# A change to a kernel

A Trainium2 kernel in Tile. Each change is traced through the code before it is run; then its result is given, and at the end why.

## The inputs

The reference program's inputs, by name, type and shape:

~~~text
L0_attn_y_all: float32 [4, 2048, 256]
L0_attn_Wq: float32 [64, 256]
L0_attn_bq: float32 [64]
L0_attn_Wk: float32 [64, 256]
L0_attn_bk: float32 [64]
L0_attn_Wv: float32 [64, 256]
L0_attn_bv: float32 [64]
L0_attn_Wo: float32 [256, 64]
L0_attn_bo: float32 [256]
L0_ffn_weight: float32 [256, 256]
L0_ffn_bias: float32 [256]
L1_attn_W_Q: float32 [256, 256]
L1_attn_W_K: float32 [256, 256]
L1_attn_W_V: float32 [256, 256]
L1_attn_W_O: float32 [256, 256]
L1_ffn_W_r: float32 [256, 256]
L1_ffn_W_k: float32 [256, 256]
L1_ffn_W_v: float32 [256, 256]
L1_ffn_mu_r: float32 [256]
L1_ffn_mu_k: float32 [256]
~~~

## The kernel

This version passes the check below.

~~~python
from contextlib import ExitStack
import numpy as np
import concourse.bacc as bacc
import concourse.bass as bass
import concourse.tile as tile
from concourse import mybir
from concourse._compat import with_exitstack
from concourse.bass_utils import run_bass_kernel_spmd
from concourse.masks import make_causal_mask, make_identity
F32 = mybir.dt.float32
F16 = mybir.dt.float16
F32R = mybir.dt.float32r
BF16 = mybir.dt.bfloat16
FP8 = mybir.dt.float8e4
I32 = mybir.dt.int32
AF = mybir.ActivationFunctionType
ALU = mybir.AluOpType
AX = mybir.AxisListType
P = 128
C = 256
CK = C // P
BLK = 512
TT = BLK // P
D0 = 64
NH = 16
DK = 16
HG = 4
NG = NH // HG
SLOT = 32
LN_EPS = 1e-5
NEG = -1e30
W2, PT = 13, 6
@with_exitstack
def seq_kernel(
    ctx: ExitStack,
    tc: tile.TileContext,
    x_in: bass.AP,
    wqk0T: bass.AP,
    bqk0: bass.AP,
    wv0T: bass.AP,
    bv0: bass.AP,
    wo0T: bass.AP,
    bo0: bass.AP,
    wfT: bass.AP,
    bf: bass.AP,
    wqkv1T: bass.AP,
    wo1T: bass.AP,
    wrT: bass.AP,
    wkT: bass.AP,
    wvT: bass.AP,
    mu: bass.AP,
    cosd: bass.AP,
    sind: bass.AP,
    out: bass.AP,
):
    nc = tc.nc
    B, T, _ = x_in.shape
    NB = T // BLK
    PSUM = bass.MemoryType.PSUM
    const = ctx.enter_context(tc.tile_pool(name="const", bufs=1))
    kv = ctx.enter_context(tc.tile_pool(name="kv", bufs=NB + 1))
    work = ctx.enter_context(tc.tile_pool(name="work", bufs=2))
    small = ctx.enter_context(tc.tile_pool(name="small", bufs=4))
    ps = ctx.enter_context(tc.tile_pool(name="ps", bufs=7, space=PSUM))
    pav = ctx.enter_context(tc.tile_pool(name="pav", bufs=1, space=PSUM))
    ident = const.tile([P, P], F32, name="ident")
    make_identity(nc, ident)
    ident_b = const.tile([P, P], BF16, name="ident_b")
    make_identity(nc, ident_b)
    ident_h = const.tile([P, P], F16, name="ident_h")
    make_identity(nc, ident_h)
    mask_b = const.tile([P, P], BF16, name="mask_b")
    make_causal_mask(nc, mask_b, mask_val=NEG)
    maskT_b = const.tile([P, P], BF16, name="maskT_b")
    nc.gpsimd.memset(maskT_b, 0.0)
    nc.gpsimd.affine_select(
        out=maskT_b, in_=maskT_b, pattern=[[1, P]], compare_op=ALU.is_ge,
        fill=NEG, base=0, channel_multiplier=-1,
    )
    mhalf = const.tile([P, TT], F32, name="mhalf")
    nc.gpsimd.memset(mhalf, -0.5)
    def load_w(ap, name, cols):
        t = const.tile([P, CK, cols], F32, name=name)
        nc.sync.dma_start(t, ap.rearrange("(k p) n -> p k n", p=P))
        return t
    def load_row(ap, name, cols):
        t = const.tile([P, cols], F32, name=name)
        nc.sync.dma_start(t, ap.partition_broadcast(P))
        return t
    def load_x(b, qb):
        t = work.tile([P, TT, C], F32, tag="x", name=f"x_{b}_{qb}", bufs=4)
        nc.sync.dma_start(
            t, x_in[b, qb * BLK : (qb + 1) * BLK, :].rearrange("(t p) c -> p t c", p=P)
        )
        return t
    order = [(b, qb) for b in range(B) for qb in range(NB)]
    xs = {order[0]: load_x(*order[0])}
    wqk0 = load_w(wqk0T, "wqk0", 4 * D0)
    wv0 = load_w(wv0T, "wv0", D0)
    bqk = const.tile([P, 2], F32, name="bqk")
    nc.sync.dma_start(bqk, bqk0)
    bv_bc = load_row(bv0, "bv_bc", D0)
    bf_bc = load_row(bf, "bf_bc", C)
    wo0 = const.tile([D0 + 1, C + 1], F32, name="wo0")
    nc.gpsimd.memset(wo0, 0.0)
    nc.gpsimd.memset(wo0[D0 : D0 + 1, C : C + 1], 1.0)
    nc.sync.dma_start(wo0[:D0, :C], wo0T)
    nc.sync.dma_start(wo0[D0 : D0 + 1, :C], bo0.rearrange("(o c) -> o c", o=1))
    wqkv1 = load_w(wqkv1T, "wqkv1", 3 * C)
    wo1 = load_w(wo1T, "wo1", C)
    wr = load_w(wrT, "wr", C)
    wk = load_w(wkT, "wk", C)
    wv = load_w(wvT, "wv", C)
    mu_sb = const.tile([P, 2, CK], F32, name="mu_sb")
    nc.sync.dma_start(mu_sb, mu)
    omu_sb = const.tile([P, 2, CK], F32, name="omu_sb")
    nc.vector.tensor_scalar(omu_sb, mu_sb, -1.0, 1.0, ALU.mult, ALU.add)
    cos_sb = const.tile([P, T // P, DK // 2], F32, name="cos_sb")
    nc.sync.dma_start(cos_sb, cosd)
    sin_sb = const.tile([P, T // P, DK // 2], F32, name="sin_sb")
    nc.sync.dma_start(sin_sb, sind)
    nsin_sb = const.tile([P, T // P, DK // 2], F32, name="nsin_sb")
    nc.vector.tensor_scalar_mul(nsin_sb, sin_sb, -1.0)
    wf16 = const.tile([P, CK, C], F16, name="wf16")
    wcf, wce, wcm = (
        work.tile([P, CK * C], F32, tag="w2", name=f"wc{i}", bufs=W2) for i in range(3)
    )
    nc.sync.dma_start(
        wcf.rearrange("p (k n) -> p k n", k=CK), wfT.rearrange("(k p) n -> p k n", p=P)
    )
    nc.vector.tensor_scalar(wcf, wcf, 448.0, -448.0, ALU.min, ALU.max)
    nc.vector.tensor_scalar(
        wce.bitcast(I32), wcf.bitcast(I32), 0x7F800000, None, ALU.bitwise_and
    )
    nc.vector.tensor_scalar(wcm, wce, 2.0**-6, 1.5 * 2.0**20, ALU.max, ALU.mult)
    nc.vector.tensor_tensor(wcf, wcf, wcm, ALU.add)
    nc.vector.tensor_tensor(
        wf16.rearrange("p k n -> p (k n)"), wcf, wcm, ALU.subtract
    )
    pads = []
    for i in range(3):
        t = const.tile([P, TT, HG, SLOT], F32R, name=f"pad{i}")
        nc.gpsimd.memset(t.bitcast(F32), 0.0)
        pads.append(t)
    ones = const.tile([P, P], F32R, name="ones")
    nc.gpsimd.memset(ones.bitcast(F32), 0.0)
    for h in range(HG):
        nc.gpsimd.memset(ones[h * SLOT : h * SLOT + 2, :].bitcast(F32), 1.0)
    parts = []
    for src, name in ((ident_b, "ident_p"), (mask_b, "mask_p"), (maskT_b, "maskT_p")):
        t = const.tile([P, HG, P], BF16, name=name)
        for h in range(HG):
            for v in range(HG):
                nc.sync.dma_start(
                    t[h * SLOT : (h + 1) * SLOT, v, :], src[v * SLOT : (v + 1) * SLOT, :]
                )
        parts.append(t)
    ident_p, mask_p, maskT_p = parts
    live = [0]
    def bank(name, dtype=F32):
        cols = BLK * (2 if dtype == F16 else 1)
        return ps.tile([P, cols], dtype, tag="sc", name=name)
    def avbank(name):
        return pav.tile([P, BLK], F32, tag="av", name=name)
    def w2(name, dtype=F32):
        live[0] += 1
        return work.tile([P, BLK], dtype, tag="w2", name=name, bufs=W2)
    def w2n(name):
        return w2(name).rearrange("p (t c) -> p t c", t=2)
    def w2t(name):
        return w2(name).rearrange("p (k n) -> p k n", k=CK)
    def done(n):
        live[0] -= n
    def full(n, keep=2):
        return live[0] + n > W2 - keep
    HALF = BLK // 2
    def stats(x, hf, tag):
        mv = small.tile([P, 2, 2], F32, tag="mv", name=f"mv_{tag}_{hf}", bufs=6)
        for j in range(2):
            st = small.tile([P, 6], F32, tag="st", name=f"st_{tag}_{hf}_{j}")
            nc.vector.bn_stats(st, x[:, 2 * hf + j, :])
            nc.vector.bn_aggr(mv[:, j, :], st)
        v = small.tile([P, 2], F32, tag="v", name=f"v_{tag}_{hf}")
        nc.gpsimd.tensor_scalar(v, mv[:, :, 1], LN_EPS, None, ALU.add)
        y = small.tile([P, 2], F32, tag="y", name=f"y_{tag}_{hf}", bufs=6)
        nc.gpsimd.tensor_tensor(y, v, mhalf[:, :2], ALU.pow)
        return mv, y
    def normalize(x, hf, my, dst):
        mv, y = my
        for j in range(2):
            nc.vector.tensor_scalar(
                dst[:, j, :], x[:, 2 * hf + j, :], mv[:, j, 0:1], y[:, j : j + 1],
                ALU.subtract, ALU.mult, saturate=False,
            )
    def transpose(src, dst, name, copy):
        pt = bank(f"pt_{name}")
        for k in range(CK):
            for j in range(2):
                at = k * HALF + j * P
                nc.tensor.transpose(pt[:, at : at + P], src[:, j, k * P : (k + 1) * P], ident)
        copy(dst, pt.rearrange("p (k n) -> p k n", k=CK))
    def token_mm(dst, lhsT, w, t):
        for k in range(CK):
            nc.tensor.matmul(
                dst, lhsT[:, k, t * P : (t + 1) * P], w[:, k, :],
                start=(k == 0), stop=(k == CK - 1),
            )
    def normal_T(x, out_to, hf, tag):
        my = stats(x, hf, tag)
        yield 0.0
        while full(2):
            yield None
        xn = w2n(f"xn_{tag}_{hf}")
        normalize(x, hf, my, xn)
        yield 0.0
        if not out_to:
            out_to.append(w2t(f"xT_{tag}_{hf}"))
        transpose(xn, out_to[0], f"{tag}_{hf}", nc.scalar.copy)
        done(1)
        yield 0.6
    def shift_pads(nm, pad, heads):
        hi, lo = pad[:, :, :heads, 0], pad[:, :, :heads, 1]
        nc.vector.tensor_copy(hi, nm)
        nc.vector.tensor_tensor(lo, nm, hi.bitcast(F32), ALU.subtract)
    def shift_rows(pad, sh, name):
        pt = bank(f"pt_{name}")
        for t in range(TT):
            nc.tensor.transpose(
                pt[:, t * P : (t + 1) * P],
                pad[:, t, :, :].rearrange("p h s -> p (h s)").bitcast(F32), ident,
            )
        nc.scalar.copy(sh, pt)
    kT0, v0, q0, ctx0, flags = {}, {}, {}, {}, set()
    def a_in(b, qb, x, hf):
        tag = f"a0_{b}_{qb}"
        while hf and (b, qb, "a", 0) not in flags:
            yield None
        to = []
        yield from normal_T(x, to, hf, tag)
        xT = to[0]
        if hf == 0:
            while full(2):
                yield None
            kT0[qb] = kv.tile([P, BLK], F32R, tag="kT0", name=f"kT_{tag}", bufs=NB)
            v0[qb] = kv.tile([P, TT, D0 + 1], F32, tag="v0", name=f"v_{tag}", bufs=NB)
            nc.gpsimd.memset(v0[qb][:, :, D0 : D0 + 1], 1.0)
            q0[b, qb] = w2(f"qh_{tag}", F32R), w2(f"ql_{tag}", F32R)
        kT, va, (qh, ql) = kT0[qb], v0[qb], q0[b, qb]
        flags.add((b, qb, "a", hf))
        cols = slice(hf * HALF, (hf + 1) * HALF)
        pq = bank(f"pq_{tag}_{hf}")
        for i in range(2):
            for k in range(CK):
                nc.tensor.matmul(
                    pq[:, i * HALF : (i + 1) * HALF], wqk0[:, k, i * P : (i + 1) * P],
                    xT[:, k, :], start=(k == 0), stop=(k == CK - 1),
                )
        for i, hi, lo, r in ((0, qh, ql, slice(0, P)), (1, kT, kT, slice(D0, P))):
            src = pq[:, i * HALF : (i + 1) * HALF]
            nc.scalar.activation(hi[:, cols], src, AF.Identity, bias=bqk[:, i : i + 1])
            nc.vector.scalar_tensor_tensor(
                lo[r, cols], src[r, :], bqk[r, i : i + 1], hi[r, cols].bitcast(F32),
                ALU.add, ALU.subtract,
            )
        yield -1.8
        pv = bank(f"pv_{tag}_{hf}")
        for j in range(2):
            token_mm(pv[:, j * D0 : (j + 1) * D0], xT, wv0, j)
        done(1)
        nc.vector.tensor_tensor(
            va[:, 2 * hf : 2 * hf + 2, :D0],
            pv[:, : 2 * D0].rearrange("p (t d) -> p t d", t=2),
            bv_bc[:, None, :].to_broadcast([P, 2, D0]),
            ALU.add,
        )
        yield 0.9
        flags.add((b, qb, "in", hf))
    def a_mid(b, qb):
        tag = f"a0_{b}_{qb}"
        while (b, qb, "in", 0) not in flags or (b, qb, "in", 1) not in flags:
            yield None
        qh, ql = q0.pop((b, qb))
        mx = small.tile([P, TT, NB], F32, tag="mx0", name=f"mx_{tag}")
        for t in range(TT):
            for kb in range(qb + 1):
                sc = bank(f"m_{tag}_{t}_{kb}")
                w = BLK if kb < qb else (t + 1) * P
                for q in (qh, ql):
                    nc.tensor.matmul(
                        sc[:, :w], q[:, t * P : (t + 1) * P], kT0[kb][:, :w],
                        start=(q is qh), stop=(kb < qb and q is ql),
                    )
                if kb == qb:
                    nc.tensor.matmul(sc[:, w - P : w], ident_b, mask_b, start=False, stop=True)
                nc.vector.reduce_max(mx[:, t, kb : kb + 1], sc[:, :w], axis=AX.X)
                if kb % 2 or kb == qb:
                    yield -0.6 * (1 + kb % 2)
        nm = small.tile([P, TT], F32, tag="nm0", name=f"nm_{tag}")
        nc.vector.tensor_reduce(nm, mx[:, :, : qb + 1], AX.X, ALU.max, negate=True)
        shift_pads(nm[:, :, None], pads[2], 1)
        yield 0.0
        while full(3):
            yield None
        sh = w2(f"sh_{tag}", F32R)
        shift_rows(pads[2], sh, f"sh_{tag}")
        yield 0.5
        av = bank(f"av_{tag}")
        nkt = (qb + 1) * TT
        last = None
        for kt in range(nkt + 1):
            now = None
            if kt < nkt:
                while full(1):
                    yield None
                sc = bank(f"s_{tag}_{kt}")
                pT = w2(f"p_{tag}_{kt}")
                c0 = max(kt - qb * TT, 0) * P
                keys = kT0[kt // TT][:, (kt % TT) * P : (kt % TT + 1) * P]
                nc.tensor.matmul(sc[:, c0:], keys, qh[:, c0:], start=True, stop=False)
                nc.tensor.matmul(sc[:, c0:], keys, ql[:, c0:], start=False, stop=False)
                diag = kt >= qb * TT
                nc.tensor.matmul(sc[:, c0:], ones, sh[:, c0:], start=False, stop=not diag)
                if diag:
                    nc.tensor.matmul(
                        sc[:, c0 : c0 + P], ident_b, maskT_b, start=False, stop=True
                    )
                nc.scalar.activation(pT[:, c0:], sc[:, c0:], AF.Exp, scale=D0**-0.5)
                now = (kt, pT, c0)
            if last is not None:
                k, p, c = last
                nc.tensor.matmul(
                    av[: D0 + 1, c:], v0[k // TT][:, k % TT, :], p[:, c:],
                    start=(k == 0), stop=(k == nkt - 1),
                )
                done(1)
            last = now
            yield -1.7
        done(3)
        cx = w2(f"cx_{tag}")[: D0 + 1, :]
        nc.scalar.copy(cx, av[: D0 + 1, :])
        yield 0.0
        ctx0[b, qb] = cx
    def a_out(b, qb, x, hf):
        tag = f"a0_{b}_{qb}"
        while (b, qb) not in ctx0:
            yield None
        cx = ctx0[b, qb]
        t2 = slice(2 * hf, 2 * hf + 2)
        for t in range(2 * hf, 2 * hf + 2):
            o = bank(f"po_{tag}_{t}")
            nc.tensor.matmul(
                o[:, : C + 1], cx[:, t * P : (t + 1) * P], wo0, start=True, stop=True
            )
            rs = small.tile([P, 1], F32, tag="rs0", name=f"rs_{tag}_{t}")
            nc.vector.reciprocal(rs, o[:, C : C + 1])
            nc.vector.scalar_tensor_tensor(
                x[:, t, :], o[:, :C], rs, x[:, t, :], ALU.mult, ALU.add
            )
        if hf:
            done(1)
        my = stats(x, hf, f"f{tag}")
        yield 1.0
        q8 = work.tile([P, 2, C], FP8, tag="q8", name=f"q8_{tag}_{hf}", bufs=2)
        normalize(x, hf, my, q8)
        q16 = work.tile([P, 2, C], F16, tag="h16", name=f"q16_{tag}_{hf}", bufs=3)
        nc.gpsimd.tensor_copy(q16, q8)
        nc.gpsimd.tensor_tensor(
            x[:, t2, :], x[:, t2, :], bf_bc[:, None, :].to_broadcast([P, 2, C]), ALU.add
        )
        yield 0.0
        pt = bank(f"ptf_{tag}_{hf}", F16)
        for k in range(CK):
            for j in range(2):
                at = k * HALF + j * P
                nc.tensor.transpose(
                    pt[:, at : at + P], q16[:, j, k * P : (k + 1) * P], ident_h
                )
        qhT = work.tile([P, CK, HALF], F16, tag="h16", name=f"qhT_{tag}_{hf}", bufs=3)
        nc.vector.tensor_copy(qhT, pt[:, :BLK].rearrange("p (k n) -> p k n", k=CK))
        yield 0.5
        po = bank(f"pof_{tag}_{hf}")
        for j in range(2):
            token_mm(po[:, j * C : (j + 1) * C], qhT, wf16, j)
        oh = work.tile([P, 2 * C], F16, tag="h16", name=f"oh_{tag}_{hf}", bufs=3)
        nc.scalar.copy(oh, po)
        xf = x[:, t2, :].rearrange("p t c -> p (t c)")
        nc.gpsimd.tensor_tensor(xf, xf, oh, ALU.add)
        yield 0.6
        flags.add((b, qb, "A", hf))
    kT1, v1, q1, xT1, roped = {}, {}, {}, {}, {}
    VW = NH * (DK + 1) + SLOT - DK - 1
    H2 = DK // 2
    def b_in(b, qb, x, hf):
        while not open_for(b, qb, 6) or (b, qb, "A", hf) not in flags:
            yield None
        to = []
        yield from normal_T(x, to, hf, f"a1_{b}_{qb}")
        xT1[b, qb, hf] = to[0]
    def b_project(b, qb):
        tag = f"a1_{b}_{qb}"
        for t in range(TT):
            while not open_for(b, qb, 3) or (b, qb, t // 2) not in xT1 or full(2):
                yield None
            if t == 0:
                v1[b, qb] = kv.tile([P, TT, VW], F32, tag="v1", name=f"v_{tag}")
                nc.gpsimd.memset(v1[b, qb], 1.0)
            xT, va = xT1[b, qb, t // 2], v1[b, qb]
            it = qb * TT + t
            pq = bank(f"pq_{tag}_{t}")
            token_mm(pq, xT, wqkv1[:, :, : 2 * C], t % 2)
            qk = w2(f"qk_{tag}_{t}")
            nc.scalar.copy(qk, pq)
            qk2 = qk.rearrange("p (h z d) -> p h z d", z=2, d=H2)
            rb = w2(f"rb_{tag}_{t}", F32R)
            rbf = rb.bitcast(F32)
            rb2 = rbf.rearrange("p (h z d) -> p h z d", z=2, d=H2)
            for z, s in ((0, nsin_sb), (1, sin_sb)):
                nc.gpsimd.tensor_tensor(
                    rb2[:, :, z, :], qk2[:, :, 1 - z, :],
                    s[:, it : it + 1, :].to_broadcast([P, 2 * NH, H2]), ALU.mult,
                )
            qk3 = qk.rearrange("p (h d) -> p h d", d=H2)
            nc.gpsimd.tensor_tensor(
                qk3, qk3, cos_sb[:, it : it + 1, :].to_broadcast([P, 4 * NH, H2]), ALU.mult
            )
            nc.gpsimd.tensor_tensor(qk, qk, rbf, ALU.add)
            roped[b, qb, t] = count[0], qk, rb
            yield -1.8
            pv = bank(f"pv_{tag}_{t}")
            token_mm(pv[:, :C], xT, wqkv1[:, :, 2 * C :], t % 2)
            if t % 2:
                done(1)
            nc.scalar.copy(
                va[:, t, : NH * (DK + 1)].rearrange("p (h d) -> p h d", h=NH)[:, :, :DK],
                pv[:, :C].rearrange("p (h d) -> p h d", h=NH),
            )
            yield 0.9
    def b_halves(b, qb):
        tag = f"a1_{b}_{qb}"
        for t in range(TT):
            while (b, qb, t) not in roped or count[0] < roped[b, qb, t][0] + 2 or full(1, 1):
                yield None
            _, qk, kn = roped[b, qb, t]
            qd = w2(f"qd_{tag}_{t}")
            nc.gpsimd.tensor_copy(
                qd.rearrange("p (h z d) -> p h z d", z=2, d=DK),
                qk[:, :C].rearrange("p (h d) -> p h d", d=DK)[:, :, None, :]
                .to_broadcast([P, NH, 2, DK]),
            )
            kn2 = kn.rearrange("p (h z d) -> p h z d", z=2, d=DK)
            rk = qk[:, C:].rearrange("p (h d) -> p h d", d=DK)
            nc.scalar.copy(kn2[:, :, 0, :], rk)
            nc.vector.tensor_tensor(
                kn2[:, :, 1, :], rk, kn2[:, :, 0, :].bitcast(F32), ALU.subtract
            )
            done(1)
            roped[b, qb, t] = count[0], kn, qd, True
            yield 0.0
    def b_slots(b, qb):
        tag = f"a1_{b}_{qb}"
        for t in range(TT):
            while (
                not q_free(b, qb) or len(roped.get((b, qb, t), ())) < 4
                or count[0] < roped[b, qb, t][0] + 1
            ):
                yield None
            _, kn, qd, _ = roped.pop((b, qb, t))
            cols = slice(t * P, (t + 1) * P)
            if t == 0:
                kT1[b, qb] = kv.tile([P, NG, BLK], F32R, tag="kT1", name=f"kT_{tag}")
                q1[b, qb] = [
                    [
                        work.tile([P, 2, BLK], F32R, tag="qT1", name=f"q{n}_{tag}_{g}", bufs=6)
                        for n in "hl"
                    ]
                    for g in range(0, NG, 2)
                ]
            pk = bank(f"pk_{tag}_{t}")
            for g in range(NG):
                nc.tensor.transpose(
                    pk[:, g * P : (g + 1) * P], kn[:, g * P : (g + 1) * P].bitcast(F32), ident
                )
            nc.scalar.copy(kT1[b, qb][:, :, cols], pk.rearrange("p (g n) -> p g n", g=NG))
            pt = bank(f"pt_{tag}_{t}")
            for g in range(NG):
                nc.tensor.transpose(
                    pt[:, g * P : (g + 1) * P], qd[:, g * P : (g + 1) * P], ident
                )
            for g, (qh, ql) in enumerate(q1[b, qb]):
                src = pt[:, 2 * g * P : 2 * (g + 1) * P].rearrange("p (g n) -> p g n", g=2)
                nc.scalar.copy(qh[:, :, cols], src)
                nc.vector.tensor_tensor(
                    ql[:, :, cols], src, qh[:, :, cols].bitcast(F32), ALU.subtract
                )
            done(2)
            yield 1.0
    def maxima(b, qb, g, s, mx):
        t, kb = divmod(s, qb + 1)
        qh, ql = (q[:, g % 2, :] for q in q1[b, qb][g // 2])
        cols = slice(t * P, (t + 1) * P)
        w = BLK if kb < qb else (t + 1) * P
        scs = [bank(f"m_{b}_{qb}_{g}_{s}_{h}") for h in range(HG)]
        for q in (qh, ql):
            for h in range(HG):
                r = slice(h * SLOT, (h + 1) * SLOT)
                nc.tensor.matmul(
                    scs[h][:, :w], q[r, cols], kT1[b, kb][r, g, :w],
                    start=(q is qh), stop=(kb < qb and q is ql),
                )
        if kb == qb:
            for v in range(HG):
                for h in range(HG):
                    r = slice(h * SLOT, (h + 1) * SLOT)
                    nc.tensor.matmul(
                        scs[h][:, w - P + v * SLOT : w], ident_p[r, v, :],
                        mask_p[r, v, v * SLOT :], start=False, stop=(v == HG - 1),
                    )
        for h in range(HG):
            nc.vector.reduce_max(mx[:, t, h, kb : kb + 1], scs[h][:, :w], axis=AX.X)
    def scores(b, qb, g, kt, sh):
        qh, ql = (q[:, g % 2, :] for q in q1[b, qb][g // 2])
        c0 = max(kt - qb * TT, 0) * P
        kcols = slice((kt % TT) * P, (kt % TT + 1) * P)
        diag = kt >= qb * TT
        scs = [bank(f"s_{b}_{qb}_{g}_{kt}_{h}") for h in range(HG)]
        for i in range(3):
            for h in range(HG):
                r = slice(h * SLOT, (h + 1) * SLOT)
                nc.tensor.matmul(
                    scs[h][:, c0:],
                    ones[r, :] if i == 2 else kT1[b, kt // TT][r, g, kcols],
                    sh[r, c0:] if i == 2 else (qh, ql)[i][r, c0:],
                    start=(i == 0), stop=(i == 2 and not diag),
                )
        if diag:
            for v in range(HG):
                for h in range(HG):
                    r = slice(h * SLOT, (h + 1) * SLOT)
                    nc.tensor.matmul(
                        scs[h][:, c0 : c0 + (v + 1) * SLOT], ident_p[r, v, :],
                        maskT_p[r, v, : (v + 1) * SLOT], start=False, stop=(v == HG - 1),
                    )
        pTs = [
            work.tile([P, BLK], F32, tag="pT", name=f"p_{b}_{qb}_{g}_{kt}_{h}", bufs=PT)
            for h in range(HG)
        ]
        return scs, pTs, c0
    def exponentials(heads, scs, pTs, c0):
        for h in heads:
            nc.scalar.activation(
                pTs[h][:, c0:], scs[h][:, c0:], AF.Exp, scale=DK**-0.5
            )
    def weighted(b, qb, g, kt, av, pTs, c0):
        for h in range(HG):
            at = (g * HG + h) * (DK + 1)
            nc.tensor.matmul(
                av[h * SLOT : (h + 1) * SLOT, c0:],
                v1[b, kt // TT][:, kt % TT, at : at + SLOT],
                pTs[h][:, c0:],
                start=(kt == 0), stop=(kt == (qb + 1) * TT - 1),
            )
    def to_tokens(g, cs, cn, tag):
        pt = bank(f"pt_{tag}")
        for t in range(TT):
            nc.tensor.transpose(pt[:, t * P : (t + 1) * P], cs[:, t * P : (t + 1) * P], ident)
        nat = pt.rearrange("p (t h s) -> p t h s", t=TT, h=HG)
        rs = small.tile([P, TT, HG], F32, tag="rs1", name=f"rs_{tag}")
        nc.vector.reciprocal(rs, nat[:, :, :, DK])
        nc.vector.tensor_tensor(
            cn[:, :, g * HG * DK : (g + 1) * HG * DK].rearrange("p t (h d) -> p t h d", h=HG),
            nat[:, :, :, :DK],
            rs[:, :, :, None].to_broadcast([P, TT, HG, DK]),
            ALU.mult,
        )
    edges = {}
    def end_half(b, qb, x, cn, hf):
        tag = f"f1_{b}_{qb}_{hf}"
        while full(2):
            yield None
        cT = w2t(f"cT_{tag}")
        transpose(cn[:, 2 * hf : 2 * hf + 2, :], cT, f"c{tag}", nc.scalar.copy)
        yield 0.6
        po = bank(f"po_{tag}")
        for j in range(2):
            token_mm(po[:, j * C : (j + 1) * C], cT, wo1, j)
        done(1)
        xh = x[:, 2 * hf : 2 * hf + 2, :].rearrange("p t c -> p (t c)")
        nc.vector.tensor_tensor(xh, po, xh, ALU.add)
        yield 1.8
        xs_ = work.tile([P, CK, HALF + 1], F32, tag="xs", name=f"xs_{tag}", bufs=2)
        cur = xs_[:, :, 1:]
        yield from normal_T(x, [cur], hf, f"f1_{b}_{qb}")
        while hf and (b, qb, 0) not in edges:
            yield None
        if (qb, hf) == (0, 0):
            nc.gpsimd.memset(xs_[:, :, 0:1], 0.0)
        else:
            nc.gpsimd.tensor_copy(xs_[:, :, 0:1], edges.pop((b, qb - (1 - hf), 1 - hf)))
        edges[b, qb, hf] = small.tile([P, CK, 1], F32, tag="edge", name=f"edge_{tag}", bufs=3)
        nc.gpsimd.tensor_copy(edges[b, qb, hf], xs_[:, :, HALF : HALF + 1])
        while full(3) or (hf and (b, qb, "mid") not in flags):
            yield None
        mix = []
        for i in (1, 0):
            m = w2t(f"mix_{tag}_{i}")
            for k in range(CK):
                nc.scalar.activation(
                    m[:, k, :], xs_[:, k, :HALF], AF.Copy, scale=omu_sb[:, i, k : k + 1]
                )
                nc.vector.scalar_tensor_tensor(
                    m[:, k, :], cur[:, k, :], mu_sb[:, i, k : k + 1], m[:, k, :],
                    ALU.mult, ALU.add,
                )
            mix.append(m)
        xk, xr = mix
        yield 0.0
        pk = bank(f"pk_{tag}")
        for d in range(CK):
            for k in range(CK):
                nc.tensor.matmul(
                    pk[:, d * HALF : (d + 1) * HALF], wk[:, k, d * P : (d + 1) * P],
                    xk[:, k, :], start=(k == 0), stop=(k == CK - 1),
                )
        done(1)
        ka = w2(f"ka_{tag}")
        nc.scalar.activation(ka, pk, AF.Relu)
        nc.gpsimd.tensor_tensor(ka, ka, ka, ALU.mult)
        flags.add((b, qb, "mid"))
        yield -1.8
        pr = bank(f"pr_{tag}")
        for j in range(2):
            token_mm(pr[:, j * C : (j + 1) * C], xr, wr, j)
        done(1)
        sg = w2(f"sg_{tag}")
        nc.scalar.activation(sg, pr, AF.Sigmoid)
        yield 1.8
        po = bank(f"pw_{tag}")
        for j in range(2):
            token_mm(po[:, j * C : (j + 1) * C], ka.rearrange("p (k n) -> p k n", k=CK), wv, j)
        nc.vector.tensor_tensor(sg, po, sg, ALU.mult)
        nc.gpsimd.tensor_tensor(xh, xh, sg, ALU.add)
        done(2)
        t0 = qb * BLK + hf * HALF
        nc.sync.dma_start(
            out[b, t0 : t0 + HALF, :].rearrange("(t p) c -> p t c", p=P),
            x[:, 2 * hf : 2 * hf + 2, :],
        )
        yield 1.8
        flags.add((b, qb, "end", hf))
    N = len(order)
    W_B, W_END = 16, 20
    def w_a(i):
        return 20 + 9 * (order[i][1] + 1) if i < N else 0
    at = [-1, NG, 0, 1]
    count = [0]
    def open_for(b, qb, ahead):
        i, g, kt, n = at
        return order.index((b, qb)) <= i or g > 2 or (g + (kt + ahead) / n >= 2 and g > 0) or (
            n <= 4 and g + (kt + ahead) / n >= 2
        )
    def q_free(b, qb):
        return order.index((b, qb)) <= at[0] or at[1] > 1
    groups = [(i, b, qb, g) for i, (b, qb) in enumerate(order) for g in range(NG)]
    steps = [TT * (qb + 1) for _, b, qb, g in groups]
    shifts = {}
    def all_maxima():
        for G, (i, b, qb, g) in enumerate(groups):
            n = steps[G]
            lead = steps[max(G - 1, 0)]
            for s in range(n):
                yield G - 1 + (s + 1) / n - 2 / lead, i
                if s == 0:
                    mx = small.tile([P, TT, HG, NB], F32, tag="mx1", name=f"mx_{b}_{qb}_{g}")
                maxima(b, qb, g, s, mx)
            nm = small.tile([P, TT, HG], F32, tag="nm1", name=f"nm_{b}_{qb}_{g}")
            nc.vector.tensor_reduce(nm, mx[:, :, :, : qb + 1], AX.X, ALU.max, negate=True)
            shift_pads(nm, pads[G % 2], HG)
    def shift_of(G):
        i, b, qb, g = groups[G]
        shifts[G] = work.tile([P, BLK], F32R, tag="sh", name=f"sh_{b}_{qb}_{g}", bufs=2)
        shift_rows(pads[G % 2], shifts[G], f"sh_{b}_{qb}_{g}")
    def a_of(i):
        b, qb = order[i]
        if i > 0:
            xs[b, qb] = load_x(b, qb)
        x = xs[b, qb]
        return [a_out(b, qb, x, 0), a_out(b, qb, x, 1), a_mid(b, qb),
                a_in(b, qb, x, 0), a_in(b, qb, x, 1)]
    def b_of(i):
        b, qb = order[i]
        x = xs[b, qb]
        return [b_slots(b, qb), b_halves(b, qb), b_project(b, qb),
                b_in(b, qb, x, 0), b_in(b, qb, x, 1)]
    def end_of(i, cn):
        b, qb = order[i]
        x = xs[b, qb]
        return [end_half(b, qb, x, cn, 0), end_half(b, qb, x, cn, 1)]
    A, Bq, E = [], [], []
    a_next, b_done, credit, left = 0, -1, 0.0, 0.0
    used = {}
    def pull(lists, floor, once=True):
        nonlocal credit, left
        moved = True
        while moved:
            moved = False
            for gens in lists:
                for gen in list(gens):
                    if credit <= floor:
                        return
                    if once and used.get(id(gen)) == count[0]:
                        continue
                    try:
                        c = next(gen)
                    except StopIteration:
                        gens.remove(gen)
                        moved = True
                        continue
                    if c is None:
                        continue
                    moved = True
                    if c >= 0:
                        used[id(gen)] = count[0]
                    credit -= abs(c)
                    left -= abs(c)
    def refill(i):
        nonlocal a_next
        if not A and a_next < min(i + 3, N):
            A.extend(a_of(a_next))
            a_next += 1
    def force(lists):
        while lists[0]:
            n = sum(len(g) for g in lists)
            before_ = left
            pull(lists, -1e9, once=False)
            count[0] += 1
            assert n != sum(len(g) for g in lists) or before_ != left or waited()
            refill(at[0])
    stalled = [0]
    def waited():
        stalled[0] += 1
        return stalled[0] < 1000
    refill(-1)
    Bq.extend(b_of(0))
    at[0] = 0
    force([Bq, A])
    b_done = 0
    mq = all_maxima()
    due, need = next(mq)
    def run_maxima(position):
        nonlocal due, need, b_done
        while due is not None and due <= position + 1e-6:
            if need > b_done:
                force([Bq, A, E])
                b_done = need
            due, need = next(mq, (None, None))
    run_maxima(-1 + (steps[0] - 1) / steps[0])
    shift_of(0)
    last = None
    tail = None
    cns = {}
    for G, (i, b, qb, g) in enumerate(groups):
        n = steps[G]
        at[:] = i, g, 0, n
        if g == 0:
            cns[i] = work.tile([P, TT, C], F32, tag="cn", name=f"cn_{b}_{qb}", bufs=2)
            credit = 0.0
            left = W_END if i > 0 else 0.0
            if i + 1 < N:
                Bq.extend(b_of(i + 1))
                left += W_B
            left += w_a(i + 2)
        av = avbank(f"av_{b}_{qb}_{g}")
        for kt in range(n):
            at[2] = kt
            count[0] += 1
            if i > 0 and (g, kt) == (0, 2):
                E.extend(end_of(i - 1, cns.pop(i - 1)))
            refill(i)
            rate = max(left, 0.0) / max((NG - g) * n - kt - 1, 1)
            credit = min(credit + rate, rate + 2.0)
            scs, pTs, c0 = scores(b, qb, g, kt, shifts[G])
            now = (b, qb, g, kt, av, pTs, c0)
            exponentials((0, 1), scs, pTs, c0)
            if tail is not None:
                to_tokens(*tail)
                done(1)
                tail = None
            if last is not None:
                weighted(*last)
                if last[2] != g:
                    cs = w2(f"cs_{G - 1}")
                    nc.scalar.copy(cs, last[4])
                    tail = (last[2], cs, cns[i] if g > 0 else cns[i - 1], f"c_{G - 1}")
            exponentials((2, 3), scs, pTs, c0)
            last = now
            if kt == n - 1 and G + 1 < len(groups):
                shift_of(G + 1)
            run_maxima(G + kt / n)
            pull([Bq, E, A], 0.0)
        if g == NG - 1:
            force([E])
    weighted(*last)
    cs = w2("cs_last")
    nc.scalar.copy(cs, last[4])
    to_tokens(NG - 1, cs, cns[N - 1], "c_last")
    done(1)
    E.extend(end_of(N - 1, cns.pop(N - 1)))
    force([E])
    last_of = {}
    for ins in list(nc.cur_bb.bb.instructions):
        e = ins.engine
        if e in (
            mybir.EngineType.PE, mybir.EngineType.Activation, mybir.EngineType.DVE,
            mybir.EngineType.Pool,
        ):
            if e in last_of:
                tc.add_manual_dep(
                    ins, last_of[e].name,
                    mybir.DependencyInfo(
                        mybir.DependencyClass.NoSync, mybir.DependencyReason.DATA
                    ),
                    reason="program order",
                )
            last_of[e] = ins
def _rope_tables(T):
    theta = np.float32(1.0) / np.float32(10000.0) ** (
        np.arange(0, DK, 2, dtype=np.float32) / np.float32(DK)
    )
    ang = np.outer(np.arange(T, dtype=np.float32), theta.astype(np.float32))
    lay = lambda a: np.ascontiguousarray(
        a.astype(np.float32).reshape(T // P, P, DK // 2).transpose(1, 0, 2)
    )
    return lay(np.cos(ang)), lay(np.sin(ang))
def kernel(**inputs):
    a = {n: np.asarray(v) for n, v in inputs.items()}
    x = a["L0_attn_y_all"]
    B, T, _ = x.shape
    cos, sin = _rope_tables(T)
    def T_(*names):
        return np.concatenate([a[n].T for n in names], axis=1)
    cols = lambda v: v.reshape(CK, P).T
    given = {
        "x": x,
        "wqk0T": T_("L0_attn_Wq", "L0_attn_Wq", "L0_attn_Wk", "L0_attn_Wk"),
        "bqk0": np.stack(
            [np.concatenate([a[n], a[n]]) for n in ("L0_attn_bq", "L0_attn_bk")], axis=1
        ),
        "wv0T": T_("L0_attn_Wv"),
        "bv0": a["L0_attn_bv"],
        "wo0T": T_("L0_attn_Wo"),
        "bo0": a["L0_attn_bo"],
        "wfT": T_("L0_ffn_weight"),
        "bf": a["L0_ffn_bias"],
        "wqkv1T": T_("L1_attn_W_Q", "L1_attn_W_K", "L1_attn_W_V"),
        "wo1T": T_("L1_attn_W_O"),
        "wrT": T_("L1_ffn_W_r"),
        "wkT": T_("L1_ffn_W_k"),
        "wvT": T_("L1_ffn_W_v"),
        "mu": np.stack([cols(a["L1_ffn_mu_r"]), cols(a["L1_ffn_mu_k"])], axis=1),
        "cosd": cos,
        "sind": sin,
    }
    nc = bacc.Bacc("TRN2", target_bir_lowering=False, num_devices=1)
    arrays, args = {}, []
    for name, v in given.items():
        v = np.ascontiguousarray(v)
        arrays[f"in_{name}"] = v
        args.append(
            nc.dram_tensor(
                f"in_{name}", v.shape, mybir.dt.from_np(v.dtype), kind="ExternalInput"
            ).ap()
        )
    args.append(nc.dram_tensor("out_y", (B, T, C), F32, kind="ExternalOutput").ap())
    with tile.TileContext(nc) as tc:
        seq_kernel(tc, *args)
    r = run_bass_kernel_spmd(nc, [arrays], core_ids=[0])
    return r.results[0]["out_y"]
~~~

## The check

Each version is built for the chip and then run in the instruction-level simulator with its race detector on. The run must end, and the outputs must be finite and agree with the reference within bounds. A version can fail by a data race, a semaphore race, a deadlock, NaN or inf, wrong values, a read of memory that it has not written, or a refusal by the build. The simulator fills memory that was never written with NaN and refuses most reads of bytes that still belong to an earlier tile. Tile gives a tile its slot at its first write; tiles of one tag take their slots in the order in which the code first writes them, while other ready work may be reordered; a deadlock over slots is found when the kernel is built. The race detector takes semaphore waits and drains, with what follows from them, as order. Queue order serves between TensorE's matmuls and transposes, except in the row-tile case below; on another engine it does not order a compute instruction's write after an earlier compute instruction's read, whatever the distance. It also counts as data races, when nothing orders them, two engines on one PSUM bank and 32-partition quadrant, reads included; two matmuls from different row tiles of one tiling mode into one bank and quadrant; and two Pool instructions in which different Q7 cores both read or both write the same 16 partitions, the cores being counted from each operand's start partition. A wait on an engine's compute instruction covers its earlier compute instructions. Most reads of SBUF or PSUM bytes last written under another tensor's name are refused, padding included.

## Change 1, to the kernel above

~~~diff
--- before.py
+++ after.py
@@ -387,11 +387,11 @@
         nc.gpsimd.tensor_tensor(xf, xf, oh, ALU.add)
         yield 0.6
         flags.add((b, qb, "A", hf))
-    kT1, v1, q1, xT1, roped = {}, {}, {}, {}, {}
+    kT1, v1, q1, xT1, qr1, roped = {}, {}, {}, {}, {}, {}
     VW = NH * (DK + 1) + SLOT - DK - 1
     H2 = DK // 2
     def b_in(b, qb, x, hf):
-        while not open_for(b, qb, 6) or (b, qb, "A", hf) not in flags:
+        while (b, qb, "A", hf) not in flags:
             yield None
         to = []
         yield from normal_T(x, to, hf, f"a1_{b}_{qb}")
@@ -399,11 +399,12 @@
     def b_project(b, qb):
         tag = f"a1_{b}_{qb}"
         for t in range(TT):
-            while not open_for(b, qb, 3) or (b, qb, t // 2) not in xT1 or full(2):
+            while (b, qb, t // 2) not in xT1 or full(2):
                 yield None
             if t == 0:
                 v1[b, qb] = kv.tile([P, TT, VW], F32, tag="v1", name=f"v_{tag}")
                 nc.gpsimd.memset(v1[b, qb], 1.0)
+                qr1[b, qb] = work.tile([P, TT, C], F32, tag="qr", name=f"qr_{tag}", bufs=1)
             xT, va = xT1[b, qb, t // 2], v1[b, qb]
             it = qb * TT + t
             pq = bank(f"pq_{tag}_{t}")
@@ -423,7 +424,8 @@
             nc.gpsimd.tensor_tensor(
                 qk3, qk3, cos_sb[:, it : it + 1, :].to_broadcast([P, 4 * NH, H2]), ALU.mult
             )
-            nc.gpsimd.tensor_tensor(qk, qk, rbf, ALU.add)
+            nc.gpsimd.tensor_tensor(qk[:, C:], qk[:, C:], rbf[:, C:], ALU.add)
+            nc.gpsimd.tensor_tensor(qr1[b, qb][:, t, :], qk[:, :C], rbf[:, :C], ALU.add)
             roped[b, qb, t] = count[0], qk, rb
             yield -1.8
             pv = bank(f"pv_{tag}_{t}")
@@ -435,18 +437,12 @@
                 pv[:, :C].rearrange("p (h d) -> p h d", h=NH),
             )
             yield 0.9
-    def b_halves(b, qb):
+    def b_keys(b, qb):
         tag = f"a1_{b}_{qb}"
         for t in range(TT):
-            while (b, qb, t) not in roped or count[0] < roped[b, qb, t][0] + 2 or full(1, 1):
+            while (b, qb, t) not in roped or count[0] < roped[b, qb, t][0] + 2:
                 yield None
-            _, qk, kn = roped[b, qb, t]
-            qd = w2(f"qd_{tag}_{t}")
-            nc.gpsimd.tensor_copy(
-                qd.rearrange("p (h z d) -> p h z d", z=2, d=DK),
-                qk[:, :C].rearrange("p (h d) -> p h d", d=DK)[:, :, None, :]
-                .to_broadcast([P, NH, 2, DK]),
-            )
+            _, qk, kn = roped.pop((b, qb, t))
             kn2 = kn.rearrange("p (h z d) -> p h z d", z=2, d=DK)
             rk = qk[:, C:].rearrange("p (h d) -> p h d", d=DK)
             nc.scalar.copy(kn2[:, :, 0, :], rk)
@@ -454,49 +450,60 @@
                 kn2[:, :, 1, :], rk, kn2[:, :, 0, :].bitcast(F32), ALU.subtract
             )
             done(1)
-            roped[b, qb, t] = count[0], kn, qd, True
             yield 0.0
-    def b_slots(b, qb):
-        tag = f"a1_{b}_{qb}"
-        for t in range(TT):
-            while (
-                not q_free(b, qb) or len(roped.get((b, qb, t), ())) < 4
-                or count[0] < roped[b, qb, t][0] + 1
-            ):
-                yield None
-            _, kn, qd, _ = roped.pop((b, qb, t))
-            cols = slice(t * P, (t + 1) * P)
             if t == 0:
                 kT1[b, qb] = kv.tile([P, NG, BLK], F32R, tag="kT1", name=f"kT_{tag}")
-                q1[b, qb] = [
-                    [
-                        work.tile([P, 2, BLK], F32R, tag="qT1", name=f"q{n}_{tag}_{g}", bufs=6)
-                        for n in "hl"
-                    ]
-                    for g in range(0, NG, 2)
-                ]
             pk = bank(f"pk_{tag}_{t}")
             for g in range(NG):
                 nc.tensor.transpose(
                     pk[:, g * P : (g + 1) * P], kn[:, g * P : (g + 1) * P].bitcast(F32), ident
                 )
-            nc.scalar.copy(kT1[b, qb][:, :, cols], pk.rearrange("p (g n) -> p g n", g=NG))
-            pt = bank(f"pt_{tag}_{t}")
-            for g in range(NG):
+            nc.scalar.copy(
+                kT1[b, qb][:, :, t * P : (t + 1) * P], pk.rearrange("p (g n) -> p g n", g=NG)
+            )
+            done(1)
+            flags.add((b, qb, "k", t))
+            yield -0.5
+    def b_queries(b, qb, pair, hf):
+        tag = f"a1_{b}_{qb}_{pair}"
+        while (
+            (b, qb, "k", 2 * hf + 1) not in flags or full(1)
+            or (pair and order.index((b, qb)) > at[0] and at[1] < 2)
+        ):
+            yield None
+        qd = w2(f"qd_{tag}_{hf}")
+        src = qr1[b, qb][:, 2 * hf : 2 * hf + 2, pair * P : (pair + 1) * P]
+        for j in range(2):
+            nc.gpsimd.tensor_copy(
+                qd[:, j * 2 * P : (j + 1) * 2 * P].rearrange("p (h z d) -> p h z d", z=2, d=DK),
+                src[:, j, :].rearrange("p (h d) -> p h d", d=DK)[:, :, None, :]
+                .to_broadcast([P, NH // 2, 2, DK]),
+            )
+        yield 0.0
+        if hf == 0:
+            q1[b, qb, pair] = [
+                work.tile([P, 2, BLK], F32R, tag="qT1", name=f"q{n}_{tag}", bufs=6)
+                for n in "hl"
+            ]
+        while (b, qb, pair) not in q1:
+            yield None
+        qh, ql = q1[b, qb, pair]
+        pt = bank(f"pt_{tag}_{hf}")
+        for g in range(2):
+            for j in range(2):
                 nc.tensor.transpose(
-                    pt[:, g * P : (g + 1) * P], qd[:, g * P : (g + 1) * P], ident
-                )
-            for g, (qh, ql) in enumerate(q1[b, qb]):
-                src = pt[:, 2 * g * P : 2 * (g + 1) * P].rearrange("p (g n) -> p g n", g=2)
-                nc.scalar.copy(qh[:, :, cols], src)
-                nc.vector.tensor_tensor(
-                    ql[:, :, cols], src, qh[:, :, cols].bitcast(F32), ALU.subtract
-                )
-            done(2)
-            yield 1.0
+                    pt[:, (2 * g + j) * P : (2 * g + j + 1) * P],
+                    qd[:, (2 * j + g) * P : (2 * j + g + 1) * P], ident,
+                )
+        cols = slice(hf * HALF, (hf + 1) * HALF)
+        src = pt.rearrange("p (g n) -> p g n", g=2)
+        nc.scalar.copy(qh[:, :, cols], src)
+        nc.vector.tensor_tensor(ql[:, :, cols], src, qh[:, :, cols].bitcast(F32), ALU.subtract)
+        done(1)
+        yield -0.5
     def maxima(b, qb, g, s, mx):
         t, kb = divmod(s, qb + 1)
-        qh, ql = (q[:, g % 2, :] for q in q1[b, qb][g // 2])
+        qh, ql = (q[:, g % 2, :] for q in q1[b, qb, g // 2])
         cols = slice(t * P, (t + 1) * P)
         w = BLK if kb < qb else (t + 1) * P
         scs = [bank(f"m_{b}_{qb}_{g}_{s}_{h}") for h in range(HG)]
@@ -518,7 +525,7 @@
         for h in range(HG):
             nc.vector.reduce_max(mx[:, t, h, kb : kb + 1], scs[h][:, :w], axis=AX.X)
     def scores(b, qb, g, kt, sh):
-        qh, ql = (q[:, g % 2, :] for q in q1[b, qb][g // 2])
+        qh, ql = (q[:, g % 2, :] for q in q1[b, qb, g // 2])
         c0 = max(kt - qb * TT, 0) * P
         kcols = slice((kt % TT) * P, (kt % TT + 1) * P)
         diag = kt >= qb * TT
@@ -648,18 +655,9 @@
         yield 1.8
         flags.add((b, qb, "end", hf))
     N = len(order)
-    W_B, W_END = 16, 20
-    def w_a(i):
-        return 20 + 9 * (order[i][1] + 1) if i < N else 0
-    at = [-1, NG, 0, 1]
+    BASE = 1.75
+    at = [0, 0, 0, 1]
     count = [0]
-    def open_for(b, qb, ahead):
-        i, g, kt, n = at
-        return order.index((b, qb)) <= i or g > 2 or (g + (kt + ahead) / n >= 2 and g > 0) or (
-            n <= 4 and g + (kt + ahead) / n >= 2
-        )
-    def q_free(b, qb):
-        return order.index((b, qb)) <= at[0] or at[1] > 1
     groups = [(i, b, qb, g) for i, (b, qb) in enumerate(order) for g in range(NG)]
     steps = [TT * (qb + 1) for _, b, qb, g in groups]
     shifts = {}
@@ -668,7 +666,7 @@
             n = steps[G]
             lead = steps[max(G - 1, 0)]
             for s in range(n):
-                yield G - 1 + (s + 1) / n - 2 / lead, i
+                yield G - 1 + (s * (lead - 1) // n / lead if g == 0 else (s + 1) / n - 2 / lead), i
                 if s == 0:
                     mx = small.tile([P, TT, HG, NB], F32, tag="mx1", name=f"mx_{b}_{qb}_{g}")
                 maxima(b, qb, g, s, mx)
@@ -684,29 +682,35 @@
         if i > 0:
             xs[b, qb] = load_x(b, qb)
         x = xs[b, qb]
+        a_load[0] += 13 + 9 * (qb + 1)
         return [a_out(b, qb, x, 0), a_out(b, qb, x, 1), a_mid(b, qb),
                 a_in(b, qb, x, 0), a_in(b, qb, x, 1)]
     def b_of(i):
         b, qb = order[i]
         x = xs[b, qb]
-        return [b_slots(b, qb), b_halves(b, qb), b_project(b, qb),
-                b_in(b, qb, x, 0), b_in(b, qb, x, 1)]
+        b_load[0], q_load[0] = 14.0, 1.0
+        Bq.extend([b_queries(b, qb, 0, 0), b_queries(b, qb, 0, 1), b_keys(b, qb),
+                   b_project(b, qb), b_in(b, qb, x, 0), b_in(b, qb, x, 1)])
+        Q.extend(b_queries(b, qb, 1, hf) for hf in range(2))
     def end_of(i, cn):
         b, qb = order[i]
         x = xs[b, qb]
-        return [end_half(b, qb, x, cn, 0), end_half(b, qb, x, cn, 1)]
-    A, Bq, E = [], [], []
-    a_next, b_done, credit, left = 0, -1, 0.0, 0.0
+        e_load[0] = 17.0
+        E.extend(end_half(b, qb, x, cn, hf) for hf in range(2))
+    A, Bq, Q, E = [], [], [], []
+    a_load, b_load, q_load, e_load = [0.0], [0.0], [0.0], [0.0]
+    loads = {id(A): a_load, id(Bq): b_load, id(Q): q_load, id(E): e_load}
+    a_next, b_done, credit = 0, -1, 0.0
     used = {}
     def pull(lists, floor, once=True):
-        nonlocal credit, left
-        moved = True
+        nonlocal credit
+        moved, some = True, False
         while moved:
             moved = False
             for gens in lists:
                 for gen in list(gens):
                     if credit <= floor:
-                        return
+                        return some
                     if once and used.get(id(gen)) == count[0]:
                         continue
                     try:
@@ -717,32 +721,50 @@
                         continue
                     if c is None:
                         continue
-                    moved = True
+                    moved = some = True
                     if c >= 0:
                         used[id(gen)] = count[0]
                     credit -= abs(c)
-                    left -= abs(c)
+                    loads[id(gens)][0] -= abs(c)
+        return some
     def refill(i):
         nonlocal a_next
-        if not A and a_next < min(i + 3, N):
+        if not A and a_next < min(i + (4 if not E and at[1] > 0 else 3), N):
+            a_load[0] = 0.0
             A.extend(a_of(a_next))
             a_next += 1
-    def force(lists):
-        while lists[0]:
-            n = sum(len(g) for g in lists)
-            before_ = left
-            pull(lists, -1e9, once=False)
+    def force(gens):
+        nonlocal credit
+        idle = 0
+        while gens:
+            credit = 2.0
+            some = pull([gens], 0.0)
+            if not some:
+                some = pull([A], 0.0)
+                refill(at[0])
             count[0] += 1
-            assert n != sum(len(g) for g in lists) or before_ != left or waited()
-            refill(at[0])
-    stalled = [0]
-    def waited():
-        stalled[0] += 1
-        return stalled[0] < 1000
-    refill(-1)
-    Bq.extend(b_of(0))
-    at[0] = 0
-    force([Bq, A])
+            idle = 0 if some else idle + 1
+            assert idle < 50
+        credit = 0.0
+    def rate_of(i, g, kt, n):
+        to = lambda where: max(where * n - (g * n + kt), 1)
+        rate = BASE
+        first = a_load[0] if a_next == i + 2 else 0.0
+        if first > 0 or Bq:
+            rate = max(rate, first / to(1.5), (first + b_load[0] + e_load[0] / 2) / to(3))
+        return max(rate, (q_load[0] + e_load[0]) / to(4))
+    A.extend(a_of(0))
+    a_next = 1
+    b_of(0)
+    A2 = a_of(1)
+    loads[id(A2)] = a_load
+    a_next = 2
+    while Bq or Q:
+        credit = 1.0
+        pull([Bq, Q, A], -1e9)
+        pull([A2], -4.0 if A else -6.0)
+        count[0] += 1
+    A.extend(A2)
     b_done = 0
     mq = all_maxima()
     due, need = next(mq)
@@ -750,7 +772,7 @@
         nonlocal due, need, b_done
         while due is not None and due <= position + 1e-6:
             if need > b_done:
-                force([Bq, A, E])
+                force(Bq)
                 b_done = need
             due, need = next(mq, (None, None))
     run_maxima(-1 + (steps[0] - 1) / steps[0])
@@ -761,23 +783,17 @@
     for G, (i, b, qb, g) in enumerate(groups):
         n = steps[G]
         at[:] = i, g, 0, n
-        if g == 0:
-            cns[i] = work.tile([P, TT, C], F32, tag="cn", name=f"cn_{b}_{qb}", bufs=2)
-            credit = 0.0
-            left = W_END if i > 0 else 0.0
-            if i + 1 < N:
-                Bq.extend(b_of(i + 1))
-                left += W_B
-            left += w_a(i + 2)
+        if g == 0 and i + 1 < N:
+            b_of(i + 1)
         av = avbank(f"av_{b}_{qb}_{g}")
         for kt in range(n):
             at[2] = kt
             count[0] += 1
             if i > 0 and (g, kt) == (0, 2):
-                E.extend(end_of(i - 1, cns.pop(i - 1)))
+                end_of(i - 1, cns.pop(i - 1))
             refill(i)
-            rate = max(left, 0.0) / max((NG - g) * n - kt - 1, 1)
-            credit = min(credit + rate, rate + 2.0)
+            rate = rate_of(i, g, kt, n)
+            credit = min(credit + rate, rate + 1.5)
             scs, pTs, c0 = scores(b, qb, g, kt, shifts[G])
             now = (b, qb, g, kt, av, pTs, c0)
             exponentials((0, 1), scs, pTs, c0)
@@ -790,22 +806,26 @@
                 if last[2] != g:
                     cs = w2(f"cs_{G - 1}")
                     nc.scalar.copy(cs, last[4])
+                    if g == 1:
+                        cns[i] = work.tile([P, TT, C], F32, tag="cn", name=f"cn_{b}_{qb}", bufs=1)
                     tail = (last[2], cs, cns[i] if g > 0 else cns[i - 1], f"c_{G - 1}")
             exponentials((2, 3), scs, pTs, c0)
             last = now
             if kt == n - 1 and G + 1 < len(groups):
                 shift_of(G + 1)
             run_maxima(G + kt / n)
-            pull([Bq, E, A], 0.0)
+            first = A if a_next == i + 2 else None
+            pull([first, E, Bq, Q] if first else [E, Bq, Q, A], 0.0)
         if g == NG - 1:
-            force([E])
+            force(E)
+            force(Q)
     weighted(*last)
     cs = w2("cs_last")
     nc.scalar.copy(cs, last[4])
     to_tokens(NG - 1, cs, cns[N - 1], "c_last")
     done(1)
-    E.extend(end_of(N - 1, cns.pop(N - 1)))
-    force([E])
+    end_of(N - 1, cns.pop(N - 1))
+    force(E)
     last_of = {}
     for ins in list(nc.cur_bb.bb.instructions):
         e = ins.engine
~~~

### Trace

1. Hunks in order.
- `b_in`, `b_project`: the `open_for` gates go. A new tile `qr1` [P,TT,C] f32 has tag `qr`, bufs=1, and the rope add is split into a key half (in place) and a query half (into `qr1`).
- `b_keys` replaces `b_halves` and the key part of `b_slots`: bank `pk`, tag `kT1`, flag "k".
- `b_queries(pair, hf)` is new: `qd` (tag w2), bank `pt`, tag `qT1` bufs=6, allocated per pair.
- `maxima`, `scores`: `q1` is keyed by pair.
- `all_maxima`: earlier due times for g == 0.
- `a_of`, `b_of`, `end_of`, `pull`, `refill` (now up to i+4), `force`, `rate_of`, prologue with `A2`: emission order only.
- `cn` gets bufs=1 and is allocated at g == 1.

2. Space. `qr` adds 4·256·4 = 4096 B per partition, and `cn` gives up one 4096 B slot. The total is unchanged.

3. Query layout. `qd` column j·256 + h·32 + z·16 + d holds token tile 2hf+j and head 8·pair+h. Slice `(2*j+g)*P` is heads 4g..4g+3 of tile j and lands at `pt` column g·256 + j·128. Viewed `p (g n)`, n = j·128 + token, written to `cols` of width 256. Group 2·pair+g is read as `q1[b,qb,g//2][:, g%2]`, which matches. Shapes [P,8,2,16] agree on both sides of the copy, and all 512 columns of `pt` are written.

4. Is `qr1` read before it is written? Flag `"k", 2*hf+1` follows `roped[t]` for t ≤ 2hf+1, set after the add into `qr1[:, t, :]`. The gate closes it. `rb[:, :C]` is read by Pool and then overwritten as `kn2` inside the same tile, which Tile tracks.

5. `qr` with one slot. The first write for block i+1 must be emitted after the last read for block i, since the tail loop chains each engine in program order. Pair 1 of block i is finished by `force(Q)` at g == 3 of block i−1, and `b_of(i+1)` comes at g == 0 of block i. Block 0 is drained by `while Bq or Q`. One slot suffices.

6. `qT1`, six slots. During block i four tiles are live. Pair 0 of i+1 takes slots five and six at any time. Pair 1 of i+1 waits for `at[1] >= 2`; `pull` runs at the end of step (g=2, kt=0), after every `scores` of groups 0 and 1, so pair 0 of block i has no later reader. No cycle.

7. Early maxima at g == 0. For block i+1 at s=0 the due time is G−1, so `run_maxima` fires at g=3, kt=0 of block i, and `force(Bq)` finishes keys and pair 0. Group 2 maxima come after `force(Q)`. `pads[G%2]` is written only on the resume after s = n−1, due (lead−1)/lead or less. With n=16, lead=12: 15·11//16 = 10. With n=4, lead=16: 3·15//4 = 11. With n=8, lead=4: 21//8 = 2. That pad was last read by `shift_of(G-2)`, long before. It is written before `shift_of(G)` at kt = lead−1, because the due time is at most (lead−2)/lead: 10/12, 11/16, 2/4.

8. `cn` with one slot. `cns[i]` is first written by `to_tokens` on DVE at g=1, kt=1. `cn[i-1]` is last read by the `cT` transposes in `end_half`, queued at (0,2). Both halves must have emitted their first step by g=1, kt=0. `E` is first or second in `pull`, credit is at least 1.75 a step, and the step needs `not full(2)`, live ≤ 9. For n=4 only three pulls fall in the window: (0,2), (0,3), (1,0). If `first` is `A`, it is pulled to exhaustion before `E`; its costs 1.7 and 1.8 can use the whole credit each step. Block qb=0 needs A of block qb=1 finished. With `refill` running ahead, `a_next` is usually i+3, so `E` leads. The risk stays open but looks modest.

9. Tag `x`, bufs=4. `refill` at g > 0 with `E` empty may load block i+3. Live then are x of i, i+1, i+2, i+3; block i−1 has ended since `E` is empty after (0,2). Four slots hold. For i=0 there is no earlier block.

10. `kT0`, `v0`, bufs=NB, keyed by qb. `refill` starts a block only when `A` is empty, so (b+1,0) starts after `a_mid` of (b,NB−1) is done. In the prologue blocks 0 and 1 run together. `a_mid(0,1)` reads `kT0[0]` and waits only on its own flags, but `A` is pulled with floor −1e9 first in each round and stays ahead. `pads[2]` is shared: `shift_pads`, `yield 0.0`, `while full(3)`, then `shift_rows`. Could block 1 overwrite the pad before block 0 transposes it? Block 0 has four negative-cost yields in its maxima and runs them in one round. Block 1 has eight banks and a credit budget, and lags; the overlap needs block 0 stalled on `full(3)`, live > 8. Live is then near 2 + 2 + 2 to 4, at most 8. It is unlikely.

11. `kT1`, `v1`, bufs NB+1. Without `open_for`, block i+1 allocates at g=0 of block i. For i = (b,NB−1), NB tiles are live and (b+1,0) takes the spare. For i = (b+1,0), block (b+1,1) takes the slot of (b,0). The last reader of `v1[b,0]` is `weighted` with kt < 4 in group 3 of block (b,NB−1), already emitted. The deferred `weighted(*last)` reads `v1[b,NB-1]` only. Closed for NB ≥ 2.

12. Emission stalls in `force`. `force(Bq)` now pulls `Bq`, then `A`, never `E`. It runs at g=3, kt=0, when `E` may still hold w2 tiles and `A` may be working on block i+2 or i+3. `pull([A])` runs whenever `Bq` is idle, for example during the `count + 2` wait of `b_keys`. `A` can raise live, but its gates are `full`, and `b_keys` has no `full` gate and frees two tiles per t. A stall needs `E` and `A` to hold more than 9 with `xT1` tiles and the tail's `cs`: A up to about 5, E up to 4, xT 2, `cs` 1. `E` leads in `pull` and has had nearly three groups, so it is normally done. An assertion at `idle == 50` is possible, not shown.

13. w2 slots. Ungated allocations (`cs`, `cx`, `ka`, `sg`) follow a `done` or use the margin of 2. In `b_keys`, `done(1)` for `qk` follows its last read, and that for `kn` follows the transposes. `qd` is released after its transposes. The count per t is +2 −2, and per query step +1 −1.

14. PSUM `sc`, seven slots. `a_mid` holds `av` across yields; `scores` or `maxima` take four. `run_maxima` and `pull` come after all four exponentials. New banks `pk` and `pt` are written and read without a yield between. In the prologue two `av` banks plus one transient fit. `pt` is read by ScalarE and then DVE; the DVE op reads `qh`, which ScalarE wrote, so the bank reads are ordered.

15. Small rings in the prologue. `stats` tiles `mv`, `y` (bufs=6) are held across yields by up to two `a_in`, then `a_out` and `b_in`. At most two per block stage are live: block 0 two, block 1 two. In steady state A 2, B 2, E 2 make 6, which fits exactly. `h16` (bufs=3) and `q8` (2) are at risk only if `a_out` of both blocks overlap; block 1 lags by its longer `a_mid`. `xs[i+1]` in `b_of` exists when `a_next ≥ i+2`; `force(Bq)` for block i emptied A of i, and `refill` then loaded the next blocks.

16. Weighing. No layout fault, unwritten read or race was found. The remaining faults are schedule-dependent. First is a slot cycle on the single `cn` slot at a block with n=4, where `pull([first, E, Bq, Q])` may starve `E`. Behind it is a stall assertion in `force`. The riskiest new access is the `to_tokens` write into `cns[i]`; it is closed by `[E, Bq, Q, A]` putting `E` first once `a_next` is past i+2. The forecast is a pass, with deadlock the likeliest alternative.

Verdict before the run: it passes the check (chance of passing: 57 in 100).

### Result

The version deadlocked.

~~~text
DeadlockException: Deadlock detected!
Tile x_2_1_21221 (needed by I-21222, InstDMACopy from kernel.py::92) is waiting for a slot of tag 'x' of pool 'work' (bufs=4); all of that tag's slots are held by x_1_1_9199, x_1_2_11854, x_1_3_14927, x_2_0_19025.
Tile cn_1_2_18200 (needed by I-18256, InstTensorTensor from kernel.py::576) is waiting for a slot of tag 'cn' of pool 'work' (bufs=1); all of that tag's slots are held by cn_1_1_15554.
Tile s_1_2_1_2_1_18304 (needed by I-18308, InstMatmult from kernel.py::536) is waiting for a slot of tag 'sc' of pool 'ps' (bufs=7); all of that tag's slots are held by av_a0_1_3_17447, m_1_2_2_2_0_18263, m_1_2_2_2_1_18264, m_1_2_2_2_2_18265, m_1_2_2_2_3_18266, pt_c_24_18249, s_1_2_1_2_0_18303.
If the tiles on a line above must be live at the same time, raise bufs= for their tag or give some of them another tag.
  line 894, in kernel: with tile.TileContext(nc) as tc:
~~~

## Trying a fix

Step 8 left this open. `cn_1_2`, with `bufs=1`, waits for `cn_1_1`; the live `av_a0_1_3` puts `A` at block i+1, so `first` precedes `E`, at n=12 too. Both halves' `cT` transposes must be emitted before `to_tokens` at (1,1); the `x` and `sc` lines likely follow.

~~~diff
--- before.py
+++ after.py
@@ -587,4 +587,5 @@
         cT = w2t(f"cT_{tag}")
         transpose(cn[:, 2 * hf : 2 * hf + 2, :], cT, f"c{tag}", nc.scalar.copy)
+        flags.add((b, qb, "cT", hf))
         yield 0.6
         po = bank(f"po_{tag}")
@@ -747,4 +748,14 @@
             assert idle < 50
         credit = 0.0
+    def free_cn(b, qb):
+        nonlocal credit
+        idle = 0
+        while (b, qb, "cT", 0) not in flags or (b, qb, "cT", 1) not in flags:
+            count[0] += 1
+            credit = 4.0
+            some = pull([E], 0.0) or pull([Bq, Q, A], 0.0)
+            idle = 0 if some else idle + 1
+            assert idle < 50
+            credit = 0.0
     def rate_of(i, g, kt, n):
         to = lambda where: max(where * n - (g * n + kt), 1)
@@ -817,4 +828,6 @@
             first = A if a_next == i + 2 else None
             pull([first, E, Bq, Q] if first else [E, Bq, Q, A], 0.0)
+            if i > 0 and (g, kt) == (1, 0):
+                free_cn(*order[i - 1])
         if g == NG - 1:
             force(E)
~~~

At the end of (1,0) the loop emits whatever `cT` transposes are missing, before `to_tokens` writes the new `cn` at (1,1). If `full(2)` blocks `E`, the other lists are pulled and free `w2` tiles. No space is added; a second `cn` slot would likely exceed SBUF. The changed emission order may expose a stall assertion, or a slot cycle in blocks after (1,2) that the first fault hid. Most blocks should be untouched, so a pass is favoured. Chance of passing: 73 in 100.

The patched version passed the check.

The run confirms that forcing both `cT` reads out before (1,1) cures the fault, in the simulator only; the patched version was not run on a chip. It did not single out starvation from `full(2)`, nor show that a second `cn` slot would not fit. The price is pacing: where `free_cn` loops, it pulls work early and ends with `credit = 0.0`. Its own `idle < 50` assertion is bounded by no proof.

## Why change 1 failed

The safe rule comes from the code: with `bufs=1` and the "program order" chain, emit every read of the old tile before the new tile's first write. A later read on another engine is safe only if nothing ahead of it in that engine's chain needs the write or anything chained behind the write. The original kernel had two `cn` slots and `force([E])` at the end of each block's last group, so the reads came before a slot's reuse. The Trainium skill, "PSUM — Partial Sum Buffer", has VectorE strictly FIFO and matmuls in program order.

On a chip. The build stops while the instructions are being ordered, so no program exists and nothing reaches a chip.

The trace in hindsight. Step 8 stated the right condition, then played it down: "With `refill` running ahead, `a_next` is usually i+3, so `E` leads." No schedule was run to support that. `refill` starts a block only `if not A`, `a_of` charges 13 + 9·4 = 49 for qb = 3, and `BASE` is 1.75, so `A` can lag at block i+1. No line forced both halves out before g = 1, since `force(E)` comes only at g = 3.

Step 8 also tied the risk to n = 4. The failure came at n = 12, with eleven pulls in the window. "Pulled to exhaustion before `E`" is false: `pull` advances each generator once per pass, and `credit <= floor` cuts off the later ones.

Step 12's "`E` leads in `pull`" rests on step 8's assumption that `a_next` is usually i+3. Step 16 named the starvation of `E`, then closed the risk with `[E, Bq, Q, A]`, the branch not taken. Apart from the fault, step 1's "earlier due times for g == 0" is not true of every block: with n=16 and lead=12 the due time at s=0 moves from G − 1 − 5/48 to G − 1, which is later. The patched version leaves `force` as it was, so step 12's stall assertion remains there and did not fire.

To carry over. When a tag drops to `bufs=1` in a kernel whose engines are chained in program order, find the line that forces every read of the old tile to be emitted before the new tile's first write, or show that neither a later read nor anything ahead of it waits, even indirectly, on that write. A credit-limited scheduler is not such a line unless each of its branches is shown to reach those readers in time.
